# A change to a kernel

A Trainium2 kernel in Tile. Each change is traced through the code before it is run; then its result is given, and at the end why.

## The inputs

From the reference program:

~~~python
kernel_name = 'mk_adj_resnorm_d4_adj_128_1f6218'
~~~

The reference program's inputs, by name, type and shape:

~~~text
x: float32 [64, 256, 128]
adj: float32 [64, 256, 256]
L0_gnn_W: float32 [256, 128]
L0_gnn_b: float32 [128]
L1_gnn_W_in: float32 [128, 128]
L1_gnn_b_in: float32 [128]
L1_gnn_W_out: float32 [128, 128]
L1_gnn_b_out: float32 [128]
L1_gnn_W_node: float32 [128, 128]
L1_gnn_b_node: float32 [128]
L1_gnn_W_upd: float32 [128, 384]
L1_gnn_b_upd: float32 [128]
L2_gnn_W0: float32 [128, 128]
L2_gnn_b0: float32 [128]
L2_gnn_W1: float32 [128, 128]
L2_gnn_b1: float32 [128]
L2_gnn_W2: float32 [128, 128]
L2_gnn_b2: float32 [128]
L3_gnn_W1: float32 [256, 128]
L3_gnn_b1: float32 [128]
L3_gnn_g1: float32 [128]
L3_gnn_be1: float32 [128]
L3_gnn_W2: float32 [256, 128]
L3_gnn_b2: float32 [128]
L3_gnn_g2: float32 [128]
L3_gnn_be2: float32 [128]
~~~

## The kernel

This version passes the check below. Parts that the changes do not touch are left out, as marked.

~~~python
from contextlib import ExitStack
import concourse.bass as bass
import concourse.tile as tile
from concourse import mybir
from concourse.bass import ds
from concourse.masks import make_identity
from concourse._compat import with_exitstack
F32 = mybir.dt.float32
BF16 = mybir.dt.bfloat16
AF = mybir.ActivationFunctionType
ALU = mybir.AluOpType
F32R = mybir.dt.float32r
FP8 = mybir.dt.float8e4
I32 = mybir.dt.int32
AX = mybir.AxisListType
P = 128
EPS = 1e-5
LOWEST = -3.0e38
SLOTS = 40
RECTS = [(0, 14, 256), (14, 2, 202), (21, 3, 36), (16, 2, 142), (18, 2, 90), (20, 1, 48), (24, 16, 12)]
SLOT_AT, TILES, _o = {}, [], 0
for _s0, _n, _w in RECTS:
    for _s in range(_s0, _s0 + _n):
        SLOT_AT[_s] = (_o, _w)
        _o += _w
WIDTH = _o
TILE = 1024
TILES = [(t, min(TILE, WIDTH - t)) for t in range(0, WIDTH, TILE)]
SURE = [256, 250, 250, 246, 244, 240, 236, 232, 226, 216, 206, 190, 176, 150, 124, 98, 68, 38, 24, 10] + [0] * 20
BIG = 2.0 ** 100
FAR = 64.0
# ... lines 32 to 42 left out
):
    nc = tc.nc
    B, N, D = x.shape
    assert N == 2 * P and D == P
    H = N // P
    Q = P // 4
    consts = ctx.enter_context(tc.tile_pool(name="consts", bufs=1))
    ident = consts.tile([P, P], F32, name="ident")
# ... lines 51 to 60 left out
        return load(bass.AP(tensor=src.tensor, offset=src.offset, ap=[[1, P], [1, 1]]), [P, 1], name)
    def spread(src, name):
        return load(bass.AP(tensor=src.tensor, offset=src.offset, ap=[[0, P], [1, P]]), [P, P], name)
# ... lines 64 to 73 left out
    for c, src in enumerate((l1_b_in, l1_b_out)):
        nc.sync.dma_start(
            b1_io[:, c * P:(c + 1) * P],
            bass.AP(tensor=src.tensor, offset=src.offset, ap=[[0, P], [1, P]]),
# ... lines 78 to 80 left out
    w2 = [load(w, [P, P], f"w2_{i}") for i, w in enumerate((l2_w0, l2_w1, l2_w2))]
    b2 = [spread(b, f"b2_{i}") for i, b in enumerate((l2_b0, l2_b1, l2_b2))]
    w3c = consts.tile([P, 2, P], F32, name="w3c")
    b3c = consts.tile([P, 1], F32, name="b3c")
    g3 = column(l3_g1, "g3")
    be3 = column(l3_be1, "be3")
    w3u = load(l3_w2.rearrange("(c p) o -> p c o", p=P), [P, 2, P], "w3u")
# ... lines 88 to 90 left out
    with tc.tile_pool(name="prep", bufs=1) as prep, tc.tile_pool(
        name="ps_prep", bufs=2, space=bass.MemoryType.PSUM
    ) as ps_prep:
        def transposed(dst, src, shape, name, part=lambda t: t):
            t = prep.tile(shape, F32, name=name)
            nc.sync.dma_start(t, src)
            for d, s in part(t) if dst is None else [(dst, t)]:
                pt = ps_prep.tile([P, P], F32, name="pt")
                nc.tensor.transpose(pt, s, ident)
# ... lines 100 to 110 left out
        nc.vector.tensor_reduce(w3m, w3, AX.X, ALU.add)
        nc.vector.tensor_scalar(w3m, w3m, 1.0 / P, None, ALU.mult)
# ... lines 113 to 115 left out
        nc.sync.dma_start(b3, bass.AP(tensor=l3_b1.tensor, offset=l3_b1.offset, ap=[[1, P], [1, 1]]))
        invp = prep.tile([P, P], F32, name="invp")
        nc.vector.memset(invp, 1.0 / P)
        pb = ps_prep.tile([P, P], F32, name="pt")
        nc.tensor.matmul(pb[:, :1], invp, b3, start=True, stop=True)
        nc.vector.tensor_sub(b3c, b3, pb[:, :1])
    class Shared:
        def __init__(self, work, state, ps_mm):
            self.work, self.state, self.ps_mm = work, state, ps_mm
# ... lines 125 to 137 stand in the diff
            for h in range(H):
                nc.vector.tensor_scalar(
                    dst[:, h], src[:, h], mv[:, h, 0:1], rs[:, h:h + 1], ALU.subtract, ALU.mult
                )
                if g is not None:
# ... lines 143 to 149 stand in the diff
                m = m.rearrange("p (h d) -> p h d", h=t.shape[1])
            nc.vector.tensor_scalar(m, t, 0.0, None, ALU.min)
            nc.scalar.activation(m, m, AF.Exp)
            nc.vector.tensor_scalar(t, t, 0.0, None, ALU.max)
            yield
            nc.vector.scalar_tensor_tensor(dst, m, -1.0, t, ALU.add, ALU.add)
        def to_features(self, xn, name):
            pt = self.psum()
            for h in range(H):
                nc.tensor.transpose(pt[:, h * P:(h + 1) * P], xn[:, h], ident)
            t = self.state.tile([P, N], F32, name=name)
            nc.scalar.copy(t, pt[:, :N])
# ... lines 162 to 168 stand in the diff
            io = work.tile([P, H, 2 * P], F32, name="io")
            pr = psum()
            for h in range(H):
                nc.tensor.matmul(pr[:, h * N:(h + 1) * N], xT[:, h * P:(h + 1) * P], w1_ioT, start=True, stop=True)
            yield
            for h in range(H):
                nc.vector.tensor_add(io[:, h], pr[:, h * N:(h + 1) * N], b1_io)
            yield from elu(io, io)
            yield
            pn = psum()
            nc.tensor.matmul(pn[:, :N], w1_nodeT, xT, start=True, stop=True)
            yield
            nd = work.tile([P, N], F32, name="nd")
            nc.vector.tensor_scalar(nd, pn[:, :N], b1_node, None, ALU.add)
            yield from elu(nd, nd)
            yield
            pg = psum()
            for h in range(H):
                nc.tensor.matmul(pg[:, :N], io[:, h, :P], aT[:, h], start=h == 0, stop=h == H - 1)
            for h in range(H):
                nc.tensor.matmul(pg[:, N:], io[:, h, P:], an[:, h], start=h == 0, stop=h == H - 1)
            yield
            ag = work.tile([P, 2, N], F32, name="ag")
            nc.scalar.copy(ag, pg.rearrange("p (c n) -> p c n", c=2))
            yield
            pu = psum()
            for h in range(H):
                cols = slice(h * P, (h + 1) * P)
# ... lines 197 to 211 stand in the diff
            pos = work.tile([P, H], F32, name="pos")
            nc.vector.tensor_scalar(pos, deg, 0.0, None, ALU.is_gt)
            nc.vector.tensor_scalar(deg, deg, 1e-30, None, ALU.max)
            dinv = work.tile([P, H], F32, name="dinv")
            nc.scalar.activation(dinv, deg, AF.Sqrt)
            yield
            nc.vector.reciprocal(dinv, dinv)
# ... lines 219 to 225 stand in the diff
            ph = psum()
            hs = work.tile([P, H, P], F32, name="hs")
            for h in range(H):
                nc.tensor.matmul(ph[:, h * P:(h + 1) * P], xT[:, h * P:(h + 1) * P], w2[0], start=True, stop=True)
            yield
            for h in range(H):
                nc.vector.tensor_add(hs[:, h], ph[:, h * P:(h + 1) * P], b2[0])
            yield from elu(hs, hs)
            yield from elu(hs, hs)
            yield
            for step in (1, 2):
                for h in range(H):
                    nc.vector.tensor_scalar(hs[:, h], hs[:, h], dinv[:, h:h + 1], None, ALU.mult)
                pa = psum()
                for h in range(H):
                    nc.tensor.matmul(pa[:, :N], hs[:, h], aT[:, h], start=h == 0, stop=h == H - 1)
                yield
                agg = work.tile([P, N], F32, name="agg")
                nc.scalar.copy(agg, pa[:, :N])
                yield
                po = psum()
# ... lines 247 to 250 left out
                hs = work.tile([P, H, P], F32, name="hs")
                for h in range(H):
                    nc.vector.scalar_tensor_tensor(
                        hs[:, h], po[:, h * P:(h + 1) * P], dinv[:, h:h + 1], b2[step], ALU.mult, ALU.add
                    )
# ... lines 256 to 262 stand in the diff
        def update(self, g, s, add_agg):
            x3 = s["x3"]
            pu = self.psum()
            for h in range(H):
                cols = slice(h * P, (h + 1) * P)
# ... lines 268 to 274 stand in the diff
            yield from self.layernorm(z, y, g3u, be3u)
            nc.vector.tensor_add(z, z, x3)
            o = self.work.tile([P, H, P], F32, name="o")
            yield from self.layernorm(o, z)
# ... lines 279 to 281 left out
    def together(*gens):
        gens = [[0, n, gen] for n, gen in gens]
        while gens:
            e = min(gens, key=lambda e: e[0] / e[1])
            e[0] += 1
            if next(e[2], gens) is gens:
                gens.remove(e)
    viol = consts.tile([P, 1 + 2 * H * H], F32, name="viol")
# ... lines 290 to 299 stand in the diff
        ones_b = cs.tile([P, P], BF16, name="ones_b")
        nc.vector.memset(ones_b, 1.0)
        many_b = cs.tile([P, P], BF16, name="many_b")
        nc.vector.memset(many_b, float(N))
        ident_r = cs.tile([P, P], F32R, name="ident_r")
        nc.vector.tensor_copy(ident_r, ident)
        ident_b = cs.tile([P, P], BF16, name="ident_b")
        nc.vector.tensor_copy(ident_b, ident)
# ... lines 308 to 310 left out
        slot1 = cs.tile([P, SLOTS], BF16, name="slot1")
# ... lines 312 to 317 left out
        g_s0, g_n, g_w = RECTS[-1]
        ROWS = SLOTS + 2
# ... lines 320 to 324 left out
        tail = cs.tile([ROWS, g_n, g_w], BF16, name="tail")
        with tc.tile_pool(name="cs_prep", bufs=1) as pp:
            t = pp.tile([P, P], F32, name="upto_f")
            nc.gpsimd.affine_select(
                out=t, in_=ones, compare_op=ALU.is_ge, fill=0.0, base=0, pattern=[[1, P]], channel_multiplier=-1
            )
            nc.vector.scalar_tensor_tensor(upto, ident, -FAR, t, ALU.mult, ALU.add)
# ... lines 332 to 336 left out
            part = pp.tile([P, 1], F32, name="part")
            nc.vector.tensor_copy(part, t)
            nc.vector.tensor_scalar(part1, part, 2.0, None, ALU.subtract)
            nc.vector.memset(part1[:3], float(SLOTS))
            nc.vector.tensor_scalar(down, iota_k[:1], -1.0, float(N - 1), ALU.mult, ALU.add)
            nc.vector.tensor_scalar(slot1, iota_k[:, :SLOTS], 1.0 - FAR, None, ALU.add)
            for h in range(H):
                for c in range(H):
                    nc.vector.tensor_scalar(
                        down_c[:, h, c:c + 1], part, -1.0, float(N - 1 - h * P), ALU.mult, ALU.add
                    )
            for t, slots in ((most, [w for s0, n, w in RECTS for _ in range(n)]), (least, SURE)):
                row = pp.tile([P, N], F32, name="slots")
                nc.vector.memset(row, 0.0)
                for w in slots:
                    if w:
                        nc.vector.tensor_scalar(row[:, :w], row[:, :w], 1.0, None, ALU.add)
                if t is most:
                    nc.vector.tensor_scalar(cover, row[:3], float(SLOTS), None, ALU.subtract)
                for hk in range(H):
                    pt = ps_mm.tile([P, 512], F32, name="mm")
                    nc.tensor.transpose(pt[:, :P], row[:, hk * P:(hk + 1) * P], ident)
# ... lines 359 to 363 left out
            nc.vector.tensor_copy(t3, t.broadcast_to([P, 3]))
            pt = ps_mm.tile([P, 512], F32, name="mm")
            nc.tensor.matmul(pt[:3, :P], t3, w3u[:, 1], start=True, stop=True)
# ... lines 367 to 370 left out
            for i in range(3):
# ... lines 372 to 374 left out
                nc.vector.scalar_tensor_tensor(total, t, ident[:3, i:i + 1], total, ALU.mult, ALU.add)
            nc.vector.tensor_scalar(ube, total, -1.0, None, ALU.mult)
            nc.vector.tensor_scalar(pick, ident[:ROWS, :ROWS], -BIG, None, ALU.mult)
            t = pp.tile([ROWS, g_n, g_w], F32, name="tail_f")
            nc.vector.memset(t, 1.0)
            nc.gpsimd.affine_select(
                out=t, in_=t, compare_op=ALU.is_equal, fill=0.0, base=-row_of(g_s0),
                pattern=[[-1, g_n], [0, g_w]], channel_multiplier=1,
            )
# ... lines 384 to 390 stand in the diff
        sh = Shared(work, state, ps_mm)
        psum = sh.psum
        def pieces(lo, hi):
            for s0, n, w in RECTS:
                ss = [s for s in range(s0, s0 + n) if lo <= SLOT_AT[s][0] < hi]
                if ss:
                    assert SLOT_AT[ss[-1]][0] + w <= hi
                    yield ss[0], len(ss), w, SLOT_AT[ss[0]][0] - lo
        def block(ap, n, w, at):
            return ap[:, at:at + n * w].rearrange("p (s k) -> p s k", s=n)
        def widen(ap, n):
            return ap.unsqueeze(1).broadcast_to([ap.shape[0], n, ap.shape[1]])
        def as_bf16(t):
            return t.bitcast(BF16).rearrange("... (n two) -> ... n two", two=2)[..., 1]
        def pick_of(slot):
            r = row_of(slot)
            return pick[:, r:r + 1].broadcast_to([ROWS, P])
        class Largest:
            def __init__(self):
                self.lanes = work.tile([P, 4, N], F32, name="lanes")
            def add(self, t, t0, tl):
                for s0, n, w, at in pieces(t0, t0 + tl):
                    src = block(t, n, w, at)
                    if s0 == 0:
                        assert n == 4 and w == N
                        nc.scalar.copy(self.lanes, src)
                        continue
                    if n > 4:
                        p = work.tile([P, 1, w], F32, name="part_m")
                        nc.vector.tensor_reduce(p[:, 0], src.rearrange("p s k -> p k s"), AX.X, ALU.max)
                        src, n = p, 1
                    lanes = self.lanes[:, :n, :w]
                    nc.vector.tensor_max(lanes, src, lanes)
            def total(self):
                r = work.tile([P, N], F32, name="total_m")
                nc.vector.tensor_reduce(r, self.lanes.rearrange("p s k -> p k s"), AX.X, ALU.max)
                return r
        def split3(dst, src):
# ... lines 429 to 436 stand in the diff
            an = state.tile([P, H, N], F32, name="an")
            nc.sync.dma_start(an, adj[ds(g, 1)].rearrange("b (h p) j -> p (b h) j", p=P))
# ... lines 439 to 446 stand in the diff
                    nc.tensor.matmul(
                        pt[:, hi * P:(hi + 1) * P], nz[:, hi, hj * P:(hj + 1) * P], ident_b, start=True, stop=True
                    )
                nc.scalar.copy(aT[:, hj], pt[:, :N])
            nzT = as_bf16(aT)
            yield
            xT = sh.to_features(xn, "xT")
            pd = psum()
            for h in range(H):
                cols = slice(h * N, (h + 1) * N)
                nc.tensor.matmul(pd[:, cols], many_b, nzT[:, h], start=True, stop=False)
                nc.tensor.matmul(pd[:, cols], ones_b[:1], down, start=False, stop=True)
            pc = psum()
# ... lines 460 to 462 left out
                    nc.tensor.matmul(
                        pc[:, c:c + 2], nzT[:, h, hi * P:(hi + 1) * P], many_b[:, :2], start=True, stop=True
                    )
# ... lines 466 to 475 stand in the diff
            for h in range(H):
                for hi in range(H):
                    sign = work.tile([P, N], BF16, name="sign")
                    nc.scalar.activation(
                        sign, pd[:, h * N:(h + 1) * N], AF.Sign, bias=kc[:, hi, h:h + 1], accum_out=more[:, h, hi:hi + 1]
                    )
# ... lines 482 to 488 stand in the diff
            perm_b = as_bf16(perm)
            yield
            pz = psum()
            for h in range(H):
                for hi in range(H):
                    nc.tensor.matmul(
                        pz[:, h * N:(h + 1) * N], nz[:, hi, h * P:(h + 1) * P], perm_b[:, h, hi],
# ... lines 496 to 498 left out
            nc.scalar.copy(nzp, pz.rearrange("p (h n) -> p h n", h=H))
            permT = hold.tile([P, H, H, N], F32, name="permT")
            for h in range(H):
                pt = psum()
# ... lines 503 to 508 left out
                nc.scalar.copy(permT[:, h].rearrange("p a n -> p (a n)"), pt)
            yield
            pr = psum()
            nc.tensor.matmul(pr, upto, nzp.rearrange("p h n -> p (h n)"), start=True, stop=True)
            rank = pair.tile([P, H, N], BF16, name="rank")
            nc.scalar.copy(rank, pr.rearrange("p (h n) -> p h n", h=H))
            pg = psum()
            nc.tensor.matmul(pg[:ROWS], ones_b[:, :ROWS], nzp.rearrange("p h n -> p (h n)"), start=True, stop=True)
            lack = hold.tile([ROWS, H, N], BF16, name="lack")
            nc.scalar.activation(
                lack, pg[:ROWS].rearrange("p (h n) -> p h n", h=H), AF.Relu, bias=part1[:ROWS], scale=-1.0
            )
            pf = psum()
# ... lines 522 to 529 left out
            nc.vector.tensor_sub(fl[:, 1:5].rearrange("p (a b) -> p a b", a=H), fv, most)
            nc.vector.scalar_tensor_tensor(
                fl[:, 5:9].rearrange("p (a b) -> p a b", a=H), fv, -1.0, least, ALU.mult, ALU.add
            )
# ... lines 534 to 553 stand in the diff
                nc.tensor.matmul(
                    pq[:, h * N:(h + 1) * N], xT[:, h * P:(h + 1) * P], w0qp.rearrange("p c o -> p (c o)"),
                    start=True, stop=True,
# ... lines 557 to 565 left out
            for h in range(H):
                fold = Largest()
                for t0, tl in TILES:
                    pt = ps_big.tile([P, TILE], F32, name="bigp")
                    for b0_ in range(0, tl, 512):
                        bl = min(512, tl - b0_)
                        for i in range(3):
                            nc.tensor.matmul(
                                pt[:, b0_:b0_ + bl], q3[:, i, h], hot[:, h, t0 + b0_:t0 + b0_ + bl],
                                start=i == 0, stop=False,
                            )
                        last = None
                        todo = []
                        for s0, n, w, at in pieces(t0 + b0_, t0 + b0_ + bl):
                            if s0 >= g_s0:
                                todo.append((pt[:, b0_ + at:b0_ + at + n * w], low,
                                             lack_t[:, h].rearrange("p s k -> p (s k)")))
                                continue
                            for i in range(n):
                                m = SURE[s0 + i]
                                if m < w:
                                    c = b0_ + at + i * w
                                    todo.append((pt[:, c + m:c + w], pick_of(s0 + i), lack[:, h, m:w]))
                        if not todo:
                            c = b0_
                            todo.append((pt[:, c:c + 2], pick_of(0), lack[:, h, 0:2]))
                        for i, (o_, l_, r_) in enumerate(todo):
                            nc.tensor.matmul(o_, l_, r_, start=False, stop=i == len(todo) - 1)
                    fold.add(pt, t0, tl)
                    yield
                mx = fold.total()
                pt = psum()
                for hk in range(H):
                    nc.tensor.transpose(pt[:, hk * P:(hk + 1) * P], mx[:, hk * P:(hk + 1) * P], ident)
                nc.scalar.copy(mk[:, h], by_half(pt))
                yield
            pm = psum()
# ... lines 603 to 609 left out
                        )
            yield
            m0 = work.tile([P, H, P], F32, name="m0")
# ... lines 613 to 627 stand in the diff
            yield
            pc = psum()
            for h in range(H):
# ... lines 631 to 635 left out
            c3 = state.tile([P, 3, H, P], BF16, name="c3")
            split3(c3, pcv[:, :, 0])
            dn = work.tile([P, H, P], F32, name="dn")
            nc.scalar.copy(dn, pcv[:, :, 1])
            c2 = work.tile([P, H], F32, name="c2")
            for h in range(H):
                sq = work.tile([P, P], F32, name="sq")
                nc.scalar.activation(sq, pcv[:, h, 0], AF.Square, scale=0.5 ** 0.5, accum_out=c2[:, h:h + 1])
            pt = psum()
            nc.tensor.matmul(pt[:, :N], w3c[:, 0], x3T, start=True, stop=True)
            cT = work.tile([P, N], F32, name="cT")
            nc.scalar.copy(cT, pt[:, :N])
            yield
            pd = psum()
            for h in range(H):
                for hi in range(H):
                    nc.tensor.matmul(
                        pd[:, h * N:(h + 1) * N], dn[:, hi], perm[:, h, hi], start=hi == 0, stop=hi == H - 1
                    )
            yield
            pdv = pd.rearrange("p (h n) -> p h n", h=H)
            dT = work.tile([P, H, N], F32, name="dT")
            nc.scalar.activation(dT, pdv, AF.Identity, bias=b3c)
# ... lines 659 to 667 stand in the diff
                rows_h, cols = slice(h * P, (h + 1) * P), slice(h * N, (h + 1) * N)
                nc.tensor.matmul(pv[:, cols], cT[:, rows_h], dT[:, h], start=True, stop=False)
                nc.tensor.matmul(pv[:, cols], half[:, :P], d2[:, h], start=False, stop=True)
            yield
            rstd = state.tile([P, H, N], F32, name="rstd")
            for h in range(H):
                nc.scalar.activation(rstd[:, h], pv[:, h * N:(h + 1) * N], AF.Relu, bias=c2[:, h:h + 1])
            nc.scalar.activation(rstd, rstd, AF.Sqrt, bias=eps_t, scale=2.0 / P)
# ... lines 676 to 709 stand in the diff
                    bl = min(512, tl - b)
                    for i in range(3):
                        nc.tensor.matmul(
                            pt[:, b:b + bl], c3[:, i, h], hot[:, h, t0 + b:t0 + b + bl], start=i == 0, stop=False
                        )
                    ps = list(pieces(t0 + b, t0 + b + bl))
                    for q in (dTh, dTl):
                        for i, (s0, n, w, at) in enumerate(ps):
                            nc.tensor.matmul(
# ... lines 719 to 744 stand in the diff
                        nc.vector.tensor_reduce(p, block(msg, n, w, at).rearrange("p s k -> p k s"), AX.X, ALU.add)
                        srcs = [p]
# ... lines 747 to 753 stand in the diff
            yield
            accs = work.tile([P, H * N], F32, name="accs")
            nc.scalar.copy(accs, acc.rearrange("p h n -> p (h n)"))
            yield
            pt = psum()
            for c in range(0, H * N, P):
                nc.tensor.transpose(pt[:, c:c + P], accs[:, c:c + P], ident)
            ak = work.tile([P, H, H, P], F32, name="ak")
            nc.scalar.copy(ak.rearrange("p a b o -> p (a b o)"), pt)
            yield
            def add_agg(dst, hi, start):
                for j, (h, hk) in enumerate((h, hk) for h in range(H) for hk in range(H)):
                    nc.tensor.matmul(
                        dst, s["permT"][:, h, hk, hi * P:(hi + 1) * P], ak[:, h, hk],
                        start=start and j == 0, stop=j == H * H - 1,
# ... lines 769 to 782 stand in the diff
            with tc.For_i(0, B, U) as g0:
                steps(g0)
    def general(ctx):
        U = next(u for u in (8, 4, 2, 1) if B % u == 0)
        CR = 16
        GR = 8
        cs = ctx.enter_context(tc.tile_pool(name="g_cs", bufs=1))
        state = ctx.enter_context(tc.tile_pool(name="g_state", bufs=3))
        work = ctx.enter_context(tc.tile_pool(name="g_work", bufs=2))
        flats = ctx.enter_context(tc.tile_pool(name="g_flats", bufs=2))
        rows = ctx.enter_context(tc.tile_pool(name="g_rows", bufs=4))
        ps_bc = ctx.enter_context(tc.tile_pool(name="g_ps_bc", bufs=5, space=bass.MemoryType.PSUM))
        ps_mm = ctx.enter_context(tc.tile_pool(name="g_ps_mm", bufs=3, space=bass.MemoryType.PSUM))
        sh = Shared(work, state, ps_mm)
        psum = sh.psum
        ones3 = cs.tile([3, P], BF16, name="ones3")
        def split3(dst, src):
            r = work.tile([P, H, N], F32, name="rest")
            nc.gpsimd.tensor_copy(dst[:, 0], src)
            nc.gpsimd.tensor_sub(r, src, dst[:, 0])
            nc.gpsimd.tensor_copy(dst[:, 1], r)
            nc.gpsimd.tensor_sub(r, r, dst[:, 1])
            nc.gpsimd.tensor_copy(dst[:, 2], r)
# ... lines 806 to 818 left out
        def first(g, s):
            xn = sh.node_tile("x0")
            nc.sync.dma_start(xn, x[ds(g, 1)].rearrange("b (h p) d -> p (b h) d", p=P))
            an = state.tile([P, H, N], F32, name="an")
            nc.sync.dma_start(an, adj[ds(g, 1)].rearrange("b (h p) j -> p (b h) j", p=P))
            a3 = state.tile([P, 3, H, N], BF16, name="a3")
            split3(a3, an)
            s.update(an=an, a3=a3)
            xT = sh.to_features(xn, "xT")
            pq = psum()
            nc.tensor.matmul(pq[:, :N], w0qp[:, 1], xT, start=True, stop=True)
            nc.tensor.matmul(pq[:, N:], w0qp[:, 0], xT, start=True, stop=True)
            pT = work.tile([P, N], F32, name="pT")
            nc.vector.tensor_scalar(pT, pq[:, :N], b0, None, ALU.add)
# ... lines 833 to 836 left out
            for c in range(N // CR):
                flat = flat_chunk(a3, c, "flat_0")
                for r in range(0, CR, 2):
                    a = row_pair(flat, r)
                    for k in range(2):
                        i = c * CR + r + k
                        t = rows.tile([P, N], F32, name="relu", bufs=16)
                        nc.scalar.activation(t, qT, AF.Relu, bias=pT[:, i:i + 1])
                        nc.vector.tensor_tensor_reduce(
                            t, t, a[:, k], 1.0, LOWEST, ALU.mult, ALU.max, hT[:, i:i + 1]
                        )
                    if r % 8 == 6:
                        yield
            pt = psum()
# ... lines 851 to 857 stand in the diff
        def middle(g, s):
            an = s["an"]
            aT = state.tile([P, H, N], F32, name="aT")
            for hj in range(H):
                pt = psum()
                for hi in range(H):
                    nc.tensor.transpose(pt[:, hi * P:(hi + 1) * P], an[:, hi, hj * P:(hj + 1) * P], ident)
                nc.scalar.copy(aT[:, hj], pt[:, :N])
# ... lines 866 to 872 stand in the diff
            pc = psum()
            nc.tensor.matmul(pc[:, :N], w3c[:, 0], x3T, start=True, stop=True)
            nc.tensor.matmul(pc[:, N:], w3c[:, 1], x3T, start=True, stop=True)
            yield
            cT = state.tile([P, N], F32, name="cT")
            nc.vector.tensor_copy(cT, pc[:, :N])
            dT = state.tile([P, N], F32, name="dT")
            nc.vector.tensor_scalar(dT, pc[:, N:], b3c, None, ALU.add)
            c2 = work.tile([P, N], F32, name="c2")
            nc.gpsimd.tensor_mul(c2, cT, cT)
            d2 = work.tile([P, N], F32, name="d2")
            nc.gpsimd.tensor_mul(d2, dT, dT)
            pv = psum()
            for h in range(H):
                rows_h, cols = slice(h * P, (h + 1) * P), slice(h * N, (h + 1) * N)
                nc.tensor.matmul(pv[:, cols], dT[:, rows_h], cT, start=True, stop=False)
                nc.tensor.matmul(pv[:, cols], half[:, :P], c2, start=False, stop=False)
                nc.tensor.matmul(pv[:, cols], d2[:, rows_h], half, start=False, stop=True)
            yield
            rstd = work.tile([P, H, N], F32, name="rstd")
            nc.vector.tensor_scalar(
                rstd, pv.rearrange("p (h n) -> p h n", h=H), 2.0 / P, 0.0, ALU.mult, ALU.max
            )
            nc.scalar.activation(rstd, rstd, AF.Sqrt, bias=eps_t)
            yield
            nc.vector.reciprocal(rstd, rstd)
            r3 = state.tile([P, 3, H, N], BF16, name="r3")
            split3(r3, rstd)
            s.update(x3T=x3T, cT=cT, dT=dT, r3=r3)
        def last(g, s):
            cT, dT = s["cT"], s["dT"]
# ... lines 904 to 909 left out
            def messages(i0):
                fr, r0 = chunk("r3", i0)
                t = rows.tile([P, GR, N], F32, name="msg", bufs=3)
                for r in range(0, GR, 2):
                    rb = row_pair(fr, r0 + r)
                    for k in range(2):
                        i = i0 + r + k
                        nc.vector.scalar_tensor_tensor(
                            t[:, r + k], cT, dT[:, i:i + 1], rb[:, k], ALU.add, ALU.mult
                        )
                nc.scalar.activation(t, t, AF.Gelu, bias=be3, scale=g3)
                return t
            def gather(i0, t):
                fa, r0 = chunk("a3", i0)
                for r in range(0, GR, 2):
                    a = row_pair(fa, r0 + r)
                    for k in range(2):
                        i = i0 + r + k
                        nc.vector.tensor_tensor_reduce(
                            t[:, r + k], t[:, r + k], a[:, k], 1.0, 0.0, ALU.mult, ALU.add, aggT[:, i:i + 1]
# ... lines 930 to 944 left out
        def run():
            nc.vector.memset(ones3, 1.0)
            with tc.For_i(0, B, U) as g0:
                ss = [{} for _ in range(U)]
                def stage(part, u):
                    return [(1, part(g0 + u, ss[u]))] if u < U else []
# ... lines 951 to 957 left out
    with tc.tile_pool(name="flag", bufs=1) as fp, tc.tile_pool(
# ... lines 959 to 968 left out
        some = fp.tile([P, 1], I32, name="some")
# ... lines 970 to 997 left out
~~~

## The check

Each version is built for the chip and then run in the instruction-level simulator with its race detector on. The run must end, and the outputs must be finite and agree with the reference within bounds. A version can fail by a data race, a semaphore race, a deadlock, NaN or inf, wrong values, a read of memory that it has not written, or a refusal by the build. The simulator fills memory that was never written with NaN and refuses most reads of bytes that still belong to an earlier tile. Tile gives a tile its slot at its first write; tiles of one tag take their slots in the order in which the code first writes them, while other ready work may be reordered; a deadlock over slots is found when the kernel is built. The race detector takes semaphore waits and drains, with what follows from them, as order. Queue order serves between TensorE's matmuls and transposes, except in the row-tile case below; on another engine it does not order a compute instruction's write after an earlier compute instruction's read, whatever the distance. It also counts as data races, when nothing orders them, two engines on one PSUM bank and 32-partition quadrant, reads included; two matmuls from different row tiles of one tiling mode into one bank and quadrant; and two Pool instructions in which different Q7 cores both read or both write the same 16 partitions, the cores being counted from each operand's start partition. A wait on an engine's compute instruction covers its earlier compute instructions. Most reads of SBUF or PSUM bytes last written under another tensor's name are refused, padding included.

## Change 1, to the kernel above

~~~diff
--- before.py
+++ after.py
@@ -125,13 +125,13 @@
         def psum(self):
             return self.ps_mm.tile([P, 512], F32, name="mm")
         def layernorm(self, dst, src, g=None, be=None):
-            st = self.work.tile([P, H, 6], F32, name="st")
-            mv = self.work.tile([P, H, 2], F32, name="mv")
+            st = self.work.tile([P, H, 6], F32, name="st", bufs=4)
+            mv = self.work.tile([P, H, 2], F32, name="mv", bufs=4)
             for h in range(H):
                 nc.vector.bn_stats(st[:, h], src[:, h])
                 nc.vector.bn_aggr(mv[:, h], st[:, h])
             yield
-            rs = self.work.tile([P, H], F32, name="rs")
+            rs = self.work.tile([P, H], F32, name="rs", bufs=4)
             nc.scalar.activation(rs, mv[:, :, 1], AF.Sqrt, bias=eps_t)
             yield
             nc.vector.reciprocal(rs, rs)
@@ -143,7 +143,7 @@
                     nc.vector.tensor_mul(dst[:, h], dst[:, h], g)
                     nc.vector.tensor_add(dst[:, h], dst[:, h], be)
         def elu(self, dst, t):
-            m = self.work.tile([P, 512], F32, name="elu_m")
+            m = self.work.tile([P, 512], F32, name="elu_m", bufs=2)
             f = t.free_size()
             m = m[:, :f]
             if len(t.shape) == 3:
@@ -162,7 +162,7 @@
             return t
         def node_tile(self, name):
             return self.state.tile([P, H, P], F32, name=name)
-        def layers_1_2(self, s, an, aT, x1, deg_of):
+        def layer_1(self, s, an, aT, x1):
             work, psum, elu = self.work, self.psum, self.elu
             xT = self.to_features(x1, "xT")
             yield
@@ -197,15 +197,18 @@
                 for c, part in enumerate((ag[:, 0], nd, ag[:, 1])):
                     nc.tensor.matmul(pu[:, cols], part[:, cols], w1_updT[:, c], start=c == 0, stop=c == 2)
             yield
-            y = work.tile([P, H, P], F32, name="y")
+            y = work.tile([P, H, P], F32, name="y", bufs=2)
             for h in range(H):
                 nc.vector.tensor_add(y[:, h], pu[:, h * P:(h + 1) * P], b1_upd)
             nc.scalar.activation(y, y, AF.Tanh)
             yield
-            nc.gpsimd.tensor_add(y, y, x1)
+            nc.vector.tensor_add(y, y, x1)
             x2 = self.node_tile("x2")
             yield from self.layernorm(x2, y)
-            yield
+            s["x2"] = x2
+        def layer_2(self, s, aT, deg_of):
+            work, psum, elu = self.work, self.psum, self.elu
+            x2 = s["x2"]
             deg = work.tile([P, H], F32, name="deg")
             deg_of(deg)
             nc.vector.tensor_scalar(deg, deg, 1.0, None, ALU.add)
@@ -219,7 +222,7 @@
             nc.vector.tensor_mul(dinv, dinv, pos)
             for h in range(H):
                 blk = aT[:, h, h * P:(h + 1) * P]
-                nc.gpsimd.tensor_add(blk, blk, ident)
+                nc.vector.tensor_add(blk, blk, ident)
             yield
             xT = self.to_features(x2, "xT")
             yield
@@ -256,7 +259,7 @@
                 if step == 1:
                     yield from elu(hs, hs)
                 yield
-            nc.gpsimd.tensor_add(hs, hs, x2)
+            nc.vector.tensor_add(hs, hs, x2)
             x3 = self.node_tile("x3")
             yield from self.layernorm(x3, hs)
             s["x3"] = x3
@@ -268,7 +271,7 @@
                 nc.tensor.matmul(pu[:, cols], s["x3T"][:, cols], w3u[:, 0], start=True, stop=False)
                 add_agg(pu[:, cols], h, False)
             yield
-            y = self.work.tile([P, H, P], F32, name="y")
+            y = self.work.tile([P, H, P], F32, name="y", bufs=2)
             for h in range(H):
                 nc.vector.tensor_add(y[:, h], pu[:, h * P:(h + 1) * P], b3u)
             z = self.work.tile([P, H, P], F32, name="z")
@@ -290,10 +293,9 @@
     nc.vector.memset(viol, 0.0)
     def sparse(ctx):
         cs = ctx.enter_context(tc.tile_pool(name="cs", bufs=1))
-        dram = ctx.enter_context(tc.tile_pool(name="dram", bufs=3, space=bass.MemoryType.DRAM))
-        ps_mm = ctx.enter_context(tc.tile_pool(name="ps_mm", bufs=2, space=bass.MemoryType.PSUM))
+        dram = ctx.enter_context(tc.tile_pool(name="dram", bufs=12, space=bass.MemoryType.DRAM))
+        ps_mm = ctx.enter_context(tc.tile_pool(name="ps_mm", bufs=3, space=bass.MemoryType.PSUM))
         ps_big = ctx.enter_context(tc.tile_pool(name="ps_big", bufs=2, space=bass.MemoryType.PSUM))
-        ps_row = ctx.enter_context(tc.tile_pool(name="ps_row", bufs=1, space=bass.MemoryType.PSUM))
         ps_acc = ctx.enter_context(tc.tile_pool(name="ps_acc", bufs=1, space=bass.MemoryType.PSUM))
         ones = cs.tile([P, P], F32, name="ones")
         nc.vector.memset(ones, 1.0)
@@ -384,7 +386,7 @@
             nc.vector.tensor_copy(tail, t)
             nc.vector.memset(tail[:1, g_n - 1], 1.0)
         state = ctx.enter_context(tc.tile_pool(name="state", bufs=2))
-        hold = ctx.enter_context(tc.tile_pool(name="hold", bufs=3))
+        hold = ctx.enter_context(tc.tile_pool(name="hold", bufs=4))
         pair = ctx.enter_context(tc.tile_pool(name="pair", bufs=1))
         work = ctx.enter_context(tc.tile_pool(name="work", bufs=1))
         big = ctx.enter_context(tc.tile_pool(name="big", bufs=2))
@@ -429,8 +431,8 @@
             r = work.tile([P, H, P], F32, name="rest")
             nc.scalar.copy(dst[:, 0], src)
             nc.vector.tensor_sub(r, src, dst[:, 0])
-            nc.gpsimd.tensor_copy(dst[:, 1], r)
-            nc.gpsimd.tensor_sub(dst[:, 2], r, dst[:, 1])
+            nc.vector.tensor_copy(dst[:, 1], r)
+            nc.vector.tensor_sub(dst[:, 2], r, dst[:, 1])
         def first(g, s):
             xn = sh.node_tile("x0")
             nc.sync.dma_start(xn, x[ds(g, 1)].rearrange("b (h p) d -> p (b h) d", p=P))
@@ -439,8 +441,8 @@
             nz = pair.tile([P, H, N], BF16, name="nz")
             nc.vector.tensor_scalar(nz, an, 1.0, None, ALU.is_equal)
             diff = pair.tile([P, H, N], F32, name="diff")
-            nc.gpsimd.tensor_sub(diff, an, nz)
-            aT = state.tile([P, H, N], F32, name="aT")
+            nc.vector.scalar_tensor_tensor(diff, an, -1.0, an, ALU.add, ALU.mult)
+            aT = state.tile([P, H, N], F32, name="aT", bufs=3)
             for hj in range(H):
                 pt = psum()
                 for hi in range(H):
@@ -466,10 +468,10 @@
             pc = pc[:, :2 * H * H].rearrange("p (a b t) -> p a b t", a=H, b=H)[:, :, :, 0]
             yield
             fl = work.tile([P, 1 + 2 * H * H], F32, name="fl")
-            nc.vector.tensor_reduce(fl[:, 0:1], diff, AX.XY, ALU.max, apply_absolute_value=True)
+            nc.scalar.activation(diff, diff, AF.Abs, accum_out=fl[:, 0:1])
             kc = work.tile([P, H, H], F32, name="kc")
             nc.vector.scalar_tensor_tensor(kc, pc, -1.0, down_c, ALU.mult, ALU.subtract)
-            dg = state.tile([P, H], F32, name="dg")
+            dg = state.tile([P, H], F32, name="dg", bufs=3)
             nc.vector.tensor_reduce(dg, pc, AX.X, ALU.add)
             s["dg"] = dg
             more = work.tile([P, H, H], F32, name="more")
@@ -482,7 +484,7 @@
             yield
             pos = work.tile([P, H, H], F32, name="place")
             nc.vector.tensor_scalar(pos, more, 0.5, 0.5 * (N - 1), ALU.mult, ALU.add)
-            perm = state.tile([P, H, H, N], F32, name="perm")
+            perm = state.tile([P, H, H, N], F32, name="perm", bufs=3)
             for h in range(H):
                 for hi in range(H):
                     nc.vector.tensor_scalar(perm[:, h, hi], iota_k, pos[:, h, hi:hi + 1], None, ALU.is_equal)
@@ -534,20 +536,27 @@
             nc.vector.tensor_max(viol, viol, fl)
             lack_t = pair.tile([ROWS, H, g_n, g_w], BF16, name="lack_t")
             for h in range(H):
-                nc.gpsimd.tensor_mul(lack_t[:, h], tail, widen(lack[:, h, :g_w], g_n))
+                nc.vector.tensor_mul(lack_t[:, h], tail, widen(lack[:, h, :g_w], g_n))
             s.update(an=an, aT=aT, perm=perm, permT=permT, lack=lack)
             yield
             hot = hold.tile([P, H, WIDTH], FP8, name="hot")
-            for h in range(H):
-                for s0, n, w in RECTS:
-                    nc.vector.tensor_tensor(
-                        block(hot[:, h], n, w, SLOT_AT[s0][0]),
-                        widen(rank[:, h, :w], n),
-                        slot1[:, s0:s0 + n].unsqueeze(2).broadcast_to([P, n, w]),
-                        ALU.is_equal,
-                        saturate=False,
+            for s0, n, w in RECTS[:-1]:
+                for i in range(n):
+                    at = SLOT_AT[s0 + i][0]
+                    nc.vector.tensor_scalar(
+                        hot[:, :, at:at + w], rank[:, :, :w], s0 + i + 1.0 - FAR, None, ALU.is_equal, saturate=False
                     )
-                    yield
+                    if i % 4 == 3 or i == n - 1:
+                        yield
+            for h in range(H):
+                nc.vector.tensor_tensor(
+                    block(hot[:, h], g_n, g_w, SLOT_AT[g_s0][0]),
+                    widen(rank[:, h, :g_w], g_n),
+                    slot1[:, g_s0:g_s0 + g_n].unsqueeze(2).broadcast_to([P, g_n, g_w]),
+                    ALU.is_equal,
+                    saturate=False,
+                )
+            yield
             s["hot"] = hot
             pq = psum()
             for h in range(H):
@@ -613,15 +622,45 @@
             nc.scalar.copy(m0, by_half(pm))
             nc.vector.tensor_max(m0, pm[:, N:].rearrange("p (h d) -> p h d", h=H), m0)
             nc.vector.tensor_add(m0, m0, own)
-            y = work.tile([P, H, P], F32, name="y")
+            y = work.tile([P, H, P], F32, name="y", bufs=2)
             nc.vector.scalar_tensor_tensor(y, m0, 0.0, xn, ALU.max, ALU.add)
             s["x1"] = sh.node_tile("x1")
             yield from sh.layernorm(s["x1"], y)
-        def middle(g, s):
+        CHUNKS = [(h, [t]) for h in range(H) for t in TILES]
+        EQUAL = RECTS[0][1] * N // TILE * TILE
+        AHEAD = 4
+        def scales(s, c):
+            h, tiles = CHUNKS[c]
+            hot, rstd = s["hot"], s["rstd"]
+            n = sum(tl for t0, tl in tiles)
+            v = big.tile([P, TILE], F32, name="v")
+            for s0, m, w, at in pieces(tiles[0][0], tiles[0][0] + n):
+                nc.vector.tensor_mul(
+                    block(v, m, w, at), block(hot[:, h, tiles[0][0]:], m, w, at), widen(rstd[:, h, :w], m)
+                )
+                yield
+            bl = P if n % 512 == 0 else n // 4
+            v4 = v[:, :n].rearrange("p (b q k) -> p b q k", q=4, k=bl)
+            pr = psum()
+            for q in range(4):
+                nc.tensor.matmul(pr[q * Q:(q + 1) * Q, :n // 4], ones[:, :Q], v4[:, :, q], start=True, stop=True)
+            row = big.tile([P, TILE // 4], F32, name="row")
+            nc.scalar.copy(row[:, :n // 4], pr[:, :n // 4])
+            line = dram.tile([1, TILE], F32, name="line")
+            nc.sync.dma_start(
+                line[:, :n].rearrange("o (b q k) -> (o q) b k", q=4, k=bl),
+                row.rearrange("(q p) n -> q p n", p=Q)[:, 0, :n // 4].rearrange("q (b k) -> q b k", k=bl),
+            )
+            for t0, tl in tiles:
+                s[h, t0] = line[:, t0 - tiles[0][0]:t0 - tiles[0][0] + tl]
+            yield
+        def second(g, s):
+            yield from sh.layer_1(s, s["an"], s["aT"], s["x1"])
+        def third(g, s):
             dg = s["dg"]
             def deg_of(deg):
                 nc.vector.tensor_scalar(deg, dg, 1.0 / N, None, ALU.mult)
-            yield from sh.layers_1_2(s, s["an"], s["aT"], s["x1"], deg_of)
+            yield from sh.layer_2(s, s["aT"], deg_of)
             yield
             x3, perm = s["x3"], s["perm"]
             x3T = sh.to_features(x3, "x3T")
@@ -659,9 +698,9 @@
             dTh = state.tile([P, H, N], F32R, name="dTh")
             nc.scalar.copy(dTh, dT)
             dTl = state.tile([P, H, N], F32R, name="dTl")
-            nc.gpsimd.tensor_sub(dTl, dT, dTh.bitcast(F32))
+            nc.vector.tensor_sub(dTl, dT, dTh.bitcast(F32))
             d2 = work.tile([P, H, N], F32, name="d2")
-            nc.gpsimd.tensor_mul(d2, dT, dT)
+            nc.scalar.activation(d2, pdv, AF.Square, bias=b3c)
             yield
             pv = psum()
             for h in range(H):
@@ -676,34 +715,11 @@
             yield
             nc.vector.reciprocal(rstd, rstd)
             s.update(x3T=x3T, c3=c3, dTh=dTh, dTl=dTl, rstd=rstd)
+            for c in range(AHEAD):
+                yield from scales(s, c)
         def last(g, s):
-            hot, rstd, c3, dTh, dTl = (s[k] for k in ("hot", "rstd", "c3", "dTh", "dTl"))
+            hot, c3, dTh, dTl = (s[k] for k in ("hot", "c3", "dTh", "dTl"))
             acc = ps_acc.tile([P, H, N], F32, name="acc")
-            def scales(h, tiles):
-                n = sum(tl for t0, tl in tiles)
-                v = big.tile([P, 2 * TILE], F32, name="v")
-                for s0, m, w, at in pieces(tiles[0][0], tiles[0][0] + n):
-                    nc.gpsimd.tensor_mul(
-                        block(v, m, w, at), block(hot[:, h, tiles[0][0]:], m, w, at), widen(rstd[:, h, :w], m)
-                    )
-                yield
-                bl = P if n % 512 == 0 else n // 4
-                v4 = v[:, :n].rearrange("p (b q k) -> p b q k", q=4, k=bl)
-                pr = ps_row.tile([P, 512], F32, name="rowp")
-                for q in range(4):
-                    nc.tensor.matmul(pr[q * Q:(q + 1) * Q, :n // 4], ones[:, :Q], v4[:, :, q], start=True, stop=True)
-                row = big.tile([P, 512], F32, name="row")
-                nc.scalar.copy(row[:, :n // 4], pr[:, :n // 4])
-                line = dram.tile([1, 2 * TILE], F32, name="line")
-                nc.sync.dma_start(
-                    line[:, :n].rearrange("o (b q k) -> (o q) b k", q=4, k=bl),
-                    row.rearrange("(q p) n -> q p n", p=Q)[:, 0, :n // 4].rearrange("q (b k) -> q b k", k=bl),
-                )
-                rs = big.tile([P, 2 * TILE], F32, name="rs_s")
-                nc.sync.dma_start(rs[:, :n], line[:, :n].broadcast_to([P, n]))
-                for i, (t0, tl) in enumerate(tiles):
-                    scale_of[h, t0] = rs[:, i * TILE:i * TILE + tl]
-                yield
             def messages(h, t0, tl):
                 pt = ps_big.tile([P, TILE], F32, name="bigp")
                 for b in range(0, tl, 512):
@@ -719,26 +735,39 @@
                                 block(pt[:, b:b + bl], n, w, at), ident_r, widen(q[:, h, :w], n),
                                 start=False, stop=q is dTl and i == len(ps) - 1,
                             )
-                msg = big.tile([P, TILE], F32, name="msg")
-                nc.vector.tensor_mul(msg[:, :tl], pt[:, :tl], scale_of.pop((h, t0)))
+                msg = big.tile([P, TILE], F32, name="msg", bufs=3)
+                nc.vector.tensor_mul(msg[:, :tl], pt[:, :tl], scale_of.pop((h, t0))[:, :tl])
                 nc.scalar.activation(msg[:, :tl], msg[:, :tl], AF.Gelu, bias=be3, scale=g3)
                 return msg
             todo = [(h, t0, tl) for h in range(H) for t0, tl in TILES]
-            chunks = [(h, TILES[i:i + 2]) for h in range(H) for i in range(0, len(TILES), 2)]
+            first_of = {(h, tiles[0][0]): c for c, (h, tiles) in enumerate(CHUNKS)}
             scale_of = {}
-            yield from scales(*chunks.pop(0))
+            def fetch(i):
+                if i < len(todo):
+                    h, t0, tl = todo[i]
+                    scale_of[h, t0] = rs = big.tile([P, TILE], F32, name="rs_s", bufs=3)
+                    nc.sync.dma_start(rs[:, :tl], s.pop((h, t0)).broadcast_to([P, tl]))
+            for i in range(2):
+                fetch(i)
             msgs = {}
             for i in range(len(todo) + 1):
                 if i < len(todo):
-                    if chunks and (i == 0 or todo[i][:2] == first_of):
-                        first_of = chunks[0][0], chunks[0][1][0][0]
-                        yield from scales(*chunks.pop(0))
+                    c = first_of.get(todo[i][:2], len(CHUNKS)) + AHEAD
+                    if c < len(CHUNKS):
+                        yield from scales(s, c)
                     msgs[i] = messages(*todo[i])
+                    fetch(i + 2)
                     yield
                 if i == 0:
                     continue
                 h, t0, tl = todo[i - 1]
                 msg = msgs.pop(i - 1)
+                if t0 > 0 and t0 + tl <= EQUAL:
+                    nc.vector.tensor_add(msg, msg, before)
+                    yield
+                before = msg
+                if t0 + 2 * TILE <= EQUAL:
+                    continue
                 for s0, n, w, at in pieces(t0, t0 + tl):
                     if n > 4:
                         p = work.tile([P, w], F32, name="part_s")
@@ -747,7 +776,7 @@
                     else:
                         srcs = [msg[:, at + k * w:at + (k + 1) * w] for k in range(n)]
                     for k, src in enumerate(srcs):
-                        nc.tensor.matmul(acc[:, h, :w], w3u[:, 1], src, start=s0 == 0 and k == 0, stop=False)
+                        nc.tensor.matmul(acc[:, h, :w], w3u[:, 1], src, start=t0 + 2 * TILE > EQUAL and t0 + tl <= EQUAL and k == 0, stop=False)
                 if t0 + tl == WIDTH:
                     nc.tensor.matmul(acc[:, h], ube, cover, start=False, stop=False)
                     nc.tensor.matmul(acc[:, h], ube, s["lack"][:3, h], start=False, stop=True)
@@ -769,14 +798,13 @@
                     )
             yield from sh.update(g, s, add_agg)
         U = next(u for u in (UNROLL, 8, 4, 2, 1) if B % u == 0)
+        STAGES = [(last, 39), (third, 32), (second, 15), (first, 34)]
         def steps(g0):
             ss = [{} for _ in range(U)]
-            def stage(part, n, u):
-                return [(n, part(g0 + u, ss[u]))] if u < U else []
-            together(*stage(first, 38, 0))
-            together(*stage(middle, 40, 0), *stage(first, 38, 1))
-            for u in range(U):
-                together(*stage(last, 28, u), *stage(middle, 40, u + 1), *stage(first, 38, u + 2))
+            for u in range(1 - len(STAGES), U):
+                together(*[
+                    (n, part(g0 + u + i, ss[u + i])) for i, (part, n) in enumerate(STAGES) if 0 <= u + i < U
+                ])
         if U == B:
             steps(0)
         else:
@@ -851,7 +879,7 @@
             for h in range(H):
                 nc.tensor.transpose(pt[:, h * P:(h + 1) * P], hT[:, h * P:(h + 1) * P], ident)
             yield
-            y = work.tile([P, H, P], F32, name="y")
+            y = work.tile([P, H, P], F32, name="y", bufs=2)
             nc.vector.tensor_add(y, xn, by_half(pt))
             s["x1"] = sh.node_tile("x1")
             yield from sh.layernorm(s["x1"], y)
@@ -866,7 +894,9 @@
             yield
             def deg_of(deg):
                 nc.vector.tensor_reduce(deg, an, AX.X, ALU.add)
-            yield from sh.layers_1_2(s, an, aT, s["x1"], deg_of)
+            yield from sh.layer_1(s, an, aT, s["x1"])
+            yield
+            yield from sh.layer_2(s, aT, deg_of)
             yield
             x3T = sh.to_features(s["x3"], "x3T")
             yield
~~~

### Trace

1. Hunks in order.
- `layernorm`: `st`, `mv`, `rs` get 4 slots; `elu_m` and `y` get 2.
- `layers_1_2` splits into `layer_1` and `layer_2`, handing `x2` over in `s`.
- GpSimd adds, `split3` tail, `lack_t`, `dTl` move to VectorE; `d2` moves to ScalarE, reading PSUM `pdv`.
- Pools: `dram` 12, `ps_mm` 3, `ps_row` removed, `hold` 4; `aT`, `dg`, `perm` 3.
- `diff` becomes (an−1)·an; `fl[:, 0:1]` becomes a ScalarE `Abs` sum.
- `hot` is built per slot with an immediate.
- `scales` works on one tile, uses `psum()`; `v`, `row` shrink; four chunks run in `third`.
- `last`: `fetch`, `msg` and `rs_s` 3 slots, running sum `before`, new `start`.
- Four stages; `general` calls both layers.

2. Constants. WIDTH = 3584+404+108+284+180+48+192 = 4800. TILES: starts 0, 1024, 2048, 3072 (1024 each) and (4096, 704). CHUNKS has 10 entries. EQUAL = 3584//1024·1024 = 3072.

3. PSUM banks: `ps_mm` 3×1, `ps_big` 2×2, `ps_acc` 512 fp32 = 1. Total 8, exactly full.

4. SBUF change per partition, in bytes. `hold` adds a slot: `hot` 9600, `permT` 4096, `lack` 1024 = 14720. `perm` +4096, `aT` +2048, `elu_m` +2048, `y` +1024, `msg` +4096, small tiles under 1 KiB. `v` 16384→8192, `row` 4096→2048, `rs_s` 16384→12288: −14336. Net about +14 KiB. Several allocations are left out, so the total cannot be formed.

5. Running sum, per h. t0=0: no add, `before = msg`, 2048 ≤ 3072, continue. t0=1024: add, 3072 ≤ 3072, continue. t0=2048: add (3072 ≤ 3072), 4096 > 3072, so it proceeds; `pieces` gives slots 8–11, n=4, w=256, holding the sum of slots 0–11. `start` is true only here at k=0. t0=3072: 4096 > EQUAL, no add, `start` false. At h=1, t0=0, `t0 > 0` keeps the old `before` out. The sum is linear, so values hold.

6. Is the shared `acc` bank cleared under an open group? The Trainium skill's "PSUM — Partial Sum Buffer" says a first matmul clears the written-bits of the whole bank. h=1's `start` comes after h=0's closing `stop=True` matmul in TensorE order, and its width 256 covers all of `acc[:, 1]`. Data of h=0 stays readable.

7. `msg` slots: at trip i, msg i is written, then msg i−1 adds msg i−2. Three live, `bufs=3`. Msg i+1 needs the slot of i−2, whose last reader is that earlier add. `rs_s`: `fetch(i + 2)` follows `messages(i)`, live i, i+1, i+2, fits in 3.

8. `scales` shapes. n=1024: bl=128, b=2, each matmul streams 256 columns into `pr[32q:32q+32]`, tile position row 0, four column tiles, so the row-tile rule does not apply. n=704: 704%512≠0, bl=176, b=1. Pieces cover `v[:, :n]`: tile 3072 is 512+202·2+108 = 1024; tile 4096 is 284+180+48+192 = 704. `row[:, :n//4]` is written on all partitions before the DMA reads it. Chunk c is made in `third` for c<4, at trip c−4 otherwise; `fetch(i + 2)` always finds `s[h, t0]`. Lines live: up to about 5 in `last` plus 4 from `third`, under 12. `rstd` (2 slots) is held by `last(u)` and `third(u+1)`.

9. Values. `slot1` is k+1−FAR, and the immediate `s0 + i + 1.0 - FAR` matches; RECTS[:-1] plus the last rectangle cover all 4800 columns for both h. (an−1)·an is zero exactly for 0 or 1, and a sum of magnitudes flags like a maximum. `Square` with `bias=b3c` equals dT². It and `dT` both read `pd` on ScalarE, one engine. `fl` and `diff` are SBUF, ordered by Tile's dependency tracking.

10. Long-lived slots in a round `last(u), third(u+1), second(u+2), first(u+3)`. `hot`, `permT`, `lack`: first to last, 4 live, 4 slots. `aT`, `dg`, `perm`: first to third, 3 of 3. `an`, `x1`: read to `second`, 2 of 2; `x2`, `x3`, `c3`, `dTh` 2 of 2. `layernorm` can be open in four stages, matching `bufs=4`.

11. Tag `xT` has 2 slots and three writers: `first`, `second`, `third`. Does it jam? `second` writes at its step 1 (ratio 0) and reads last at `pn`, about step 4–5 of 15 (ratio near 0.27). `first` writes at step 2 (ratio 0.03) and holds until `pq`, roughly step 15 (0.4). `third` writes at its step 3 (ratio 2/32 = 0.06), so a third tile is traced while two are live. It must wait for `second`'s release. Its source `pt` holds one `mm` slot meanwhile, leaving two.

12. Can `second` reach `pn` with two `mm` slots? Order of `mm` first writes in a full round: `last` scales `pr`; `second` `pt`; `first` two `pt`; `last` step 2 continues pieces (one yield per piece, so `pr` comes at its step 2); `first` step 2: `pt`, `pd`, `pc`; `first` step 3 (ratio 2/34 = 0.059) reads `pc` and `pd`; `third` step 3 `pt` (stuck); `second` step 2 (0.067) `pr`, then `pn`. Correction to the list: `pr` of `last` is at its second step, not its first. `pd` and `pc` are released by `kc`, `dg` and the `Sign` activations, none needing `xT` of `third`. Each later `mm` tile frees itself through readers: `pr` through `io`, whose single slot only `second` uses. `fl`, `kc`, `more`, `sign` are local to `first`. `pn` then gets a slot, `xT` frees, and `third` proceeds. No cycle appears, provided ready work overtakes the waiting ScalarE copy, which Tile's scheduling allows. A step needing all three `mm` slots does not fall in this window: `pz` and the `permT` `pt` tiles free one by one.

13. `elu_m` (2 slots): users are `second` and `third`, each one at a time, across one yield. `y` (2 slots): `first`, `second` and `update` all write late in the round; each is released by its own layernorm, which has its slots, and by no later `y`. `rest`: written and read inside one `split3` call without a yield. `bigp`: each tile is consumed within its step.

14. Removed `ps_row` block: its slot wait passes to the `mm` tag. In `general`, the two layers run in sequence with larger slot counts. The FP8 `tensor_scalar` carries `saturate=False`; whether `dTl` as F32R from VectorE needs more, the Trainium skill does not say.

15. No fault follows from the printed lines. Remaining risks in order: SBUF growth of about 14 KiB against an unknown total, then a slot deadlock on `xT` with `mm`, closed by `pn` being obtainable with two slots. The riskiest new access is `nc.vector.tensor_add(msg, msg, before)`, closed by `bufs=3` on `msg`. The forecast is a pass.

Verdict before the run: it passes the check (chance of passing: 66 in 100).

### Result

The version deadlocked.

~~~text
DeadlockException: Deadlock detected!
Tile dinv_1591 (needed by I-1592, InstActivation from kernel.py::219) is waiting for a slot of tag 'dinv' (without tag= or offset=, a tile's tag is its name) of pool 'work' (bufs=1); all of that tag's slots are held by dinv_1041.
Tile an_1600 (needed by I-1601, InstDMACopy from kernel.py::440) is waiting for a slot of tag 'an' (without tag= or offset=, a tile's tag is its name) of pool 'state' (bufs=2); all of that tag's slots are held by an_1050, an_670.
Tile x0_2487 (needed by I-2488, InstDMACopy from kernel.py::438) is waiting for a slot of tag 'x0' (without tag= or offset=, a tile's tag is its name) of pool 'state' (bufs=2); all of that tag's slots are held by x0_1048, x0_1598.
Tile deg_2474 (needed by I-2475, InstTensorScalarPtr from kernel.py::662) is waiting for a slot of tag 'deg' (without tag= or offset=, a tile's tag is its name) of pool 'work' (bufs=1); all of that tag's slots are held by deg_1585.
Tile xT_1102 (needed by I-1103, InstTensorCopy from kernel.py::161) is waiting for a slot of tag 'xT' (without tag= or offset=, a tile's tag is its name) of pool 'state' (bufs=2); all of that tag's slots are held by xT_1046, xT_1068.
If the tiles on a line above must be live at the same time, raise bufs= for their tag or give some of them another tag.
  line 1024, in kernel: with tile.TileContext(nc) as tc:
~~~

## Trying a fix

The key line is `xT_1102`: two `xT` slots, held by `xT_1046` and `xT_1068`. Recounted for the round `third(0)`, `second(1)`, `first(2)`, these are the tiles of `third` step 3, `second` step 1 and `first` step 2. Step 12 of the trace misses the order within tag `mm`. `third` step 4 (ratio 3/32) writes `ph` from `xT_1102`; `second` writes `pn` only at step 5 (4/15), and `first` writes `pq` later still. Both must follow `ph`, which waits for `xT_1102`, so neither holder is released. The `dinv`, `an`, `x0` and `deg` lines follow from these stalled stages. Splitting the layers over concurrent stages created the third `xT` user. The repair must supply a third `xT` slot; more `mm` slots would not change the order, and PSUM is full.

~~~diff
--- before.py
+++ after.py
@@ -158,5 +158,5 @@
             for h in range(H):
                 nc.tensor.transpose(pt[:, h * P:(h + 1) * P], xn[:, h], ident)
-            t = self.state.tile([P, N], F32, name=name)
+            t = self.state.tile([P, N], F32, name=name, **({"bufs": 3} if name == "xT" else {}))
             nc.scalar.copy(t, pt[:, :N])
             return t
~~~

Each round writes three `xT` tiles, and every reader precedes the next round's first one, so three slots break the cycle before `ph`. The cost is 1024 bytes per partition in `sparse` and none in `general`, whose `state` already has 3. Remaining risks are the unknown SBUF total and a hidden wait on `y`, which has three writers for two slots; by the stage weights `second` should finish with its tile before `first` writes its own. A pass is likelier than not. Chance of passing: 77 in 100.

The patched version passed the check.

The run confirms that a third `xT` slot clears the build and no second fault shows; the patched version was not run on a chip. It cures the fault with no added order, giving up only the stated space. "these are the tiles" is an inference, since the message names no stage, and "Each round writes three `xT` tiles" is false: only rounds with `first`, `second` and `third` do. "The repair must supply a third `xT` slot" is too strong: a tag of its own for one stage's tile, or an order that traces `second`'s `pn` before `ph`, would also break this cycle. The `y` forecast rests partly on left-out lines.

## Why change 1 failed

The deciding rule is Tile's, as the check states it, not a skill page's: tiles of one tag are first written in the order in which the code writes them. Before the change both layers ran in sequence in `layers_1_2`, inside `middle`. The first layer's `pn` was therefore traced before the second layer's `xT`, and at most two `xT` tiles were live.

On a chip. The build stops while the instructions are being ordered, so no program exists and nothing reaches a chip.

The trace in hindsight. Step 11 found three live `xT` tiles on two slots. Step 12 dismissed this by counting free slots: "`pn` then gets a slot, `xT` frees, and `third` proceeds." Its list went from "`second` step 2 (0.067) `pr`" to "then `pn`" and left out `ph`, so "ready work overtakes" could not help.

Two counts were also off. `last`'s first `scales` call is chunk 4, the 704-column tile with four pieces, so its `pr` comes at step 5, not step 2. Step 7 names one last reader for every message tile, but the tile at 2048 is last read by its own `acc` matmuls, since the tile at 3072 adds no `before`; the three slots still suffice. The printed yields put `pq` at step 17 or later (16/34 = 0.47), not "roughly step 15". Step 15's space risk did not arise: the patched version holds three `xT` slots in place of two and builds.

To carry over. When splitting an interleaved stage leaves more live tiles of a tag than it has slots, list in traced order every tile that the waiting stage writes next, and check whether the readers that would free the slot write a later tile of the same shared tag (here `mm`). A free slot in that tag does not help, because its first writes keep code order.
